# A change to a kernel

A Trainium2 kernel in raw Bass. Each change is traced through the code before it is run; then its result is given, and at the end why.

## The inputs

The reference program's inputs, by name, type and shape:

~~~text
x: float32 [4096, 256]
adj: float32 [4096, 4096]
L0_gnn_W: float32 [256, 256]
L0_gnn_b: float32 [256]
L1_gnn_W: float32 [256, 256]
~~~

## The kernel

This version passes the check below.

~~~python
from contextlib import ExitStack
import concourse.bass as bass
from concourse import mybir
P = 128
N = 4096
F = 256
T = N // P
PAIRS = T // 2
GT = 8
GROUPS = T // GT
WT = 16
SLOTS = GT // 2
KS = 8
CS = 4
KT = F // P
HALF = N // 2
BITS = 32
G = F + 2
F32 = mybir.dt.float32
F32R = mybir.dt.float32r
BF16 = mybir.dt.bfloat16
I32 = mybir.dt.int32
U8 = mybir.dt.uint8
U16 = mybir.dt.uint16
U32 = mybir.dt.uint32
ALU = mybir.AluOpType
ACT = mybir.ActivationFunctionType
LN_EPS = 1e-5
EPS = 1e-10
ATANH_MAX = 0.99999988079071044921875
SERIES_BELOW = 0.25
SERIES = [1.0 / (2 * n + 1) for n in range(9)]
def adj_resnorm(nc, x, adj, w0, bias, w1, out):
    x_rows = x.rearrange("(k w c) f -> w k (c f)", k=KS, c=CS)
    out_rows = out.rearrange("(k w c) f -> k w (c f)", k=KS, c=CS)
    adj_rows = adj.rearrange("(k w c) j -> k c w j", k=KS, c=CS)
    with ExitStack() as ctx:
        def sb(name, shape, dt):
            return ctx.enter_context(nc.sbuf_tensor(name, shape, dt))
        def psum(name, shape, dt):
            return ctx.enter_context(nc.psum_tensor(name, shape, dt))
        def sem(name):
            return ctx.enter_context(nc.semaphore(name))
        feats = sb("feats", [P, T, 2, G], F32R)
        bits = sb("bits", [P, 2, N], U16)
        nodes = sb("nodes", [P, T, F], F32)
        wide = sb("wide", [P, T * G], F32)
        planes = sb("planes", [P, BITS, 2 * P], U16)
        pass0 = sb("pass0", [P, BITS * 2 * P], U16)
        ones_zeros = sb("ones_zeros", [P, 2, BITS, P], F32R)
        w0_sb = sb("w0_sb", [P, KT, F], F32)
        w1_sb = sb("w1_sb", [P, KT, F], F32)
        bias_sb = sb("bias_sb", [P, F], F32)
        ident = sb("ident", [P, P], F32)
        ones_bf = sb("ones_bf", [P, 1], BF16)
        junk = sb("junk", [P, F], F32)
        junk2 = sb("junk2", [P, F], F32)
        stats = sb("stats", [P, GT, 6], F32)
        moments = sb("moments", [P, GT, 2], F32)
        rows_of = {n: sb(n, [P, T], F32) for n in (
            "inv_deg", "mean", "ratio", "mx_ss", "nom_ss", "u_ss")}
        small = {n: sb(n, [P, T], F32) for n in (
            "half", "neg_half", "rstd", "x_norm", "v0", "v1", "v2", "v3", "arg", "fun", "atanh", "gamma1", "scale",
            "ss", "den", "alpha", "mx_norm", "inv_den", "coef", "length", "warm")}
        spread = sb("spread", [P, GROUPS, 2, GT], F32)
        roots = sb("roots", [P, GROUPS, 2, GT], F32)
        exponents = sb("exponents", [P, 2, GT], F32)
        below = sb("below", [P, T], U32)
        mask = pass0[:, 0:N].bitcast(U8).rearrange("p (b j) -> p b j", b=2)
        mask_words = pass0[:, 0:N].bitcast(I32).rearrange("p (b j) -> p b j", b=2)
        colsum = pass0[:, N:N + N // 2].bitcast(I32)
        colsum_bytes = pass0[:, N:N + N // 2].bitcast(U8)
        fold4 = pass0[:, 6144:7168].bitcast(I32)
        fold2 = pass0[:, 7168:7680].bitcast(I32)
        packed = pass0[:, 7680:8192].bitcast(I32).rearrange("p (b j) -> p b j", b=2)
        packed_f32 = pass0[:, 7680:8192].bitcast(F32).rearrange("p (b j) -> p b j", b=2)
        planes_of = [planes[:, :, :], pass0[:, :].rearrange("p (s i) -> p s i", s=BITS)]
        scratch = planes[:, :, :].rearrange("p b i -> p (b i)")
        xT = scratch[:, 0:2 * 2 * F].bitcast(F32).rearrange("p (b f) -> p b f", b=2)
        hid = scratch[:, 4 * F:8 * F].bitcast(F32).rearrange("p (b f) -> p b f", b=2)
        x_ring = nodes[:, 0:2 * CS, :]
        counts = pass0[:, 0:N].bitcast(BF16)
        x1_ring = pass0[:, 0:N].bitcast(F32).rearrange("p (b f) -> p b f", b=GT)
        x1T = pass0[:, 6144:7168].bitcast(F32).rearrange("p (b f) -> p b f", b=2)
        chunks = wide[:, 0:4 * HALF].rearrange("p (q j) -> p q j", q=4)
        x_again = wide[:, 0:T * F].rearrange("p (t f) -> p t f", t=T)
        mx = x_again
        sums = wide[:, :].rearrange("p (t g) -> p t g", t=T)
        p_rows = psum("p_rows", [P, 2, 512], F32)
        p_dense = psum("p_dense", [P, 2, 512], F32)
        p_bits = psum("p_bits", [P, 512], F32)
        p_sums = psum("p_sums", [P, 2, 512], F32)
        p_deg = psum("p_deg", [P, 512], F32)
        w_landed = sem("w_landed")
        x_landed = [sem(f"x_landed{i}") for i in range(2)]
        xa_landed = [sem(f"xa_landed{i}") for i in range(GROUPS)]
        adj_landed = [sem(f"adj_landed{i}") for i in range(4)]
        const_ready = sem("const_ready")
        x_transposed = sem("x_transposed")
        xT_stored = sem("xT_stored")
        dense_done = sem("dense_done")
        split_step = sem("split_step")
        chunk_masked = sem("chunk_masked")
        fold_step = sem("fold_step")
        packed_ready = sem("packed_ready")
        bytes_counted = sem("bytes_counted")
        bits_transposed = sem("bits_transposed")
        bits_stored = sem("bits_stored")
        unpacked = sem("unpacked")
        converted = sem("converted")
        product_done = sem("product_done")
        sums_stored = sem("sums_stored")
        counts_ready = sem("counts_ready")
        deg_done = sem("deg_done")
        wait_passed = sem("wait_passed")
        x1_ready = sem("x1_ready")
        mx_stored = sem("mx_stored")
        feats_ready = sem("feats_ready")
        nom_ss_done = sem("nom_ss_done")
        hid_ready = sem("hid_ready")
        hi_done = sem("hi_done")
        step = sem("step")
        square_arg = sem("square_arg")
        pow_arg = sem("pow_arg")
        pow_done = sem("pow_done")
        act_arg = sem("act_arg")
        act_done = sem("act_done")
        warmed = sem("warmed")
        u_ss_done = sem("u_ss_done")
        rows_out = sem("rows_out")
        out_stored = sem("out_stored")
        block = ctx.enter_context(nc.Block())
        @block.sync
        def _(sp):
            sp.dma_start(w0_sb[:, :, :], w0.rearrange("(k p) n -> p k n", p=P)).then_inc(w_landed, 16)
            sp.dma_start(bias_sb[:, :], bias.rearrange("(a n) -> a n", a=1).broadcast_to((P, F))).then_inc(w_landed, 16)
            sp.dma_start(w1_sb[:, :, :], w1.rearrange("(k p) n -> p k n", p=P)).then_inc(w_landed, 16)
            with sp.Fori(0, KS) as k:
                for c in range(CS):
                    for h in range(2):
                        q = 2 * (c % 2) + h
                        sp.wait_ge(chunk_masked, 2 * CS * k + 2 * c + h + 1)
                        sp.dma_start(chunks[:, q, :], adj_rows[bass.ds(k, 1), c, :, h * HALF:(h + 1) * HALF])\
                            .then_inc(adj_landed[q], 16)
            for g in range(GROUPS):
                sp.wait_ge(chunk_masked, 4 + 2 * T - GROUPS + g + 1)
                sp.dma_start(x_again[:, GT * g:GT * (g + 1), :].rearrange("p (k c) f -> p k (c f)", c=CS),
                             x_rows[:, GT // CS * g:GT // CS * (g + 1), :]).then_inc(xa_landed[g], 16)
            with sp.Fori(0, GROUPS) as g:
                for h in range(2):
                    k = 2 * g + h
                    sp.wait_ge(rows_out, k + 1)
                    sp.dma_start(out_rows[bass.ds(k, 1), :, :],
                                 nodes[:, bass.ds(CS * k, CS), :].rearrange("p c f -> p (c f)"))\
                        .then_inc(out_stored, 16)
            sp.wait_ge(out_stored, 16 * KS)
        @block.gpsimd
        def _(pool):
            pool.memset(ident[:, :], 0.0).then_inc(const_ready, 1)
            pool.wait_ge(const_ready, 1)
            pool.affine_select(out=ident[:, :], in_=ident[:, :], compare_op=ALU.not_equal, fill=1.0, base=0,
                               pattern=[[-1, P]], channel_multiplier=1).then_inc(const_ready, 1)
            pool.memset(ones_bf[:, :], 1.0).then_inc(const_ready, 1)
            pool.memset(small["half"][:, :], 0.5)
            pool.memset(small["neg_half"][:, :], -0.5)
            pool.memset(exponents[:, 0, :], -0.5)
            pool.memset(exponents[:, 1, :], 0.5)
            pool.memset(colsum, 0)
            pool.memset(feats[:, :, 0, F + 1:G].bitcast(F32), 1.0)
            pool.memset(feats[:, :, 1, F + 1:G].bitcast(F32), 0.0).then_inc(const_ready, 1)
            pool.wait_ge(const_ready, 4)
            pool.sem_inc(bytes_counted, 2)
            with pool.Fori(0, PAIRS) as v:
                for b in range(2):
                    pool.wait_ge(chunk_masked, 4 + 4 * v + 2 * b + 2)
                    pool.wait_ge(bytes_counted, 2 + 2 * v + b)
                    pool.tensor_tensor(colsum, colsum, mask_words[:, b, :], ALU.add)\
                        .then_inc(bytes_counted, 1)
            def power(n, exponent, width):
                pool.wait_ge(pow_arg, n + 1)
                pool.tensor_tensor(small["v1"][:, 0:width], small["v0"][:, 0:width], exponent[:, 0:width], ALU.pow)\
                    .then_inc(pow_done, 1)
            for q in range(GROUPS):
                pool.wait_ge(pow_arg, q + 1)
                pool.tensor_tensor(roots[:, q, :, :], spread[:, q, :, :], exponents[:, :, :], ALU.pow)\
                    .then_inc(pow_done, 1)
            for q in range(T // WT):
                power(GROUPS + q, small["half"], WT)
            with pool.Fori(0, GROUPS) as g:
                power(GROUPS + T // WT + 3 * g, small["half"], 2 * GT)
                power(GROUPS + T // WT + 3 * g + 1, small["half"], GT)
                power(GROUPS + T // WT + 3 * g + 2, small["neg_half"], GT)
        @block.scalar
        def _(act):
            def load_x(k, par):
                act.dma_start(x_ring[:, par * CS:(par + 1) * CS, :].rearrange("p c f -> p (c f)"),
                              x_rows[:, bass.ds(k, 1), :]).then_inc(x_landed[par], 16)
            act.sem_inc(nom_ss_done, 1)
            act.sem_inc(u_ss_done, 1)
            act.sem_inc(warmed, 1)
            act.sem_inc(mx_stored, 4)
            load_x(0, 0)
            load_x(1, 1)
            def store_xT(n, b, dst=xT):
                act.wait_ge(x_transposed, n + 1)
                act.wait_ge(dense_done, n + 1)
                act.activation(dst[:, b, :], p_rows[:, b, 0:F], ACT.Copy).then_inc(xT_stored, 1)
            def high_part(n, b):
                act.wait_ge(hid_ready, 2 + n + 1)
                act.activation(feats[:, bass.ds(n, 1), 0, 0:F], hid[:, b, :], ACT.Copy).then_inc(hi_done, 1)
            def chunk(kk, last):
                for par in range(2):
                    for c in range(CS):
                        n = 8 * kk + 4 * par + c
                        if not (last and par == 1 and c == CS - 1):
                            store_xT(n + 1, (c + 1) % 2)
                        high_part(n, c % 2)
                        if c == CS - 2 and not last:
                            act.wait_ge(x_landed[par], 16 * (kk + 1))
                            load_x(2 * kk + 2 + par, par)
            def store_bits(v):
                act.wait_ge(bits_transposed, 2 + 2 * v + 2)
                act.activation(bits[:, :, bass.ds(2 * P * v, 2 * P)],
                               p_bits[:, 0:2 * P].bitcast(U16).rearrange("p (i h) -> p h i", h=2),
                               ACT.Copy).then_inc(bits_stored, 1)
            store_xT(0, 0)
            with act.Fori(0, KS // 4) as kk:
                chunk(kk, False)
            store_bits(0)
            for kk in range(KS // 4, KS // 2):
                chunk(kk, kk == KS // 2 - 1)
            def convert(v, b, buf=0):
                act.wait_ge(unpacked, v + 1)
                act.wait_ge(product_done, 2 * v + b + 1)
                act.activation(ones_zeros[:, b, :, :], planes_of[buf][:, :, b * P:(b + 1) * P], ACT.Copy)\
                    .then_inc(converted, 1)
            def store_sums(n, dst, src):
                act.wait_ge(product_done, 2 + n + 1)
                act.activation(dst, src, ACT.Copy).then_inc(sums_stored, 1)
            def store0(s, b):
                store_sums(2 * s + b, nodes[:, bass.ds(2 * s + b, 1), :], p_sums[:, b, 0:F])
            def store1(s, b):
                act.wait_ge(product_done, 2 + T + 2 * s + b + 1)
                act.wait_ge(nom_ss_done, 2 * s + b + 1)
                act.activation(junk[:, :], p_sums[:, b, 0:F], ACT.Square,
                               accum_out=rows_of["nom_ss"][:, bass.ds(2 * s + b, 1)]).then_inc(nom_ss_done, 1)
                act.wait_ge(nom_ss_done, 2 * s + b + 2)
                store_sums(T + 2 * s + b, sums[:, bass.ds(2 * s + b, 1), :], p_sums[:, b, 0:G])
            convert(0, 0)
            with act.Fori(0, PAIRS - 1) as s:
                convert(s, 1)
                store_bits(s + 1)
                convert(s + 1, 0)
                store0(s, 0)
                store0(s, 1)
            convert(PAIRS - 1, 1)
            store0(PAIRS - 1, 0)
            store0(PAIRS - 1, 1)
            def function(n, which, following, width=GT):
                act.wait_ge(act_arg, n + 1)
                act.activation(small["fun"][:, 0:width], small["arg"][:, 0:width], which).then_inc(act_done, 1)
                act.wait_ge(warmed, n + 1)
                act.activation(small["warm"][:, 0:1], small["half"][:, 0:1], following).then_inc(warmed, 1)
            def rows_of_group(q, served, last=False):
                for i in range(GT):
                    t = GT * q + i
                    b = i % 2
                    if not (last and i == GT - 1):
                        store_xT(T + t + 1, (b + 1) % 2, x1T)
                    act.wait_ge(dense_done, 2 + T + t + 1)
                    act.activation(mx[:, bass.ds(t, 1), :], p_dense[:, b, 0:F], ACT.Copy).then_inc(mx_stored, 1)
                    act.wait_ge(mx_stored, 4 + 2 * t)
                    act.activation(junk[:, :], p_dense[:, b, 0:F], ACT.Square,
                                   accum_out=rows_of["mx_ss"][:, bass.ds(t, 1)]).then_inc(mx_stored, 1)
                    if i in served:
                        function(*served[i])
            store_xT(T, 0, x1T)
            rows_of_group(0, {})
            rows_of_group(1, {})
            rows_of_group(2, {1: (0, ACT.Ln, ACT.Tanh, T)})
            rows_of_group(3, {3: (1, ACT.Tanh, ACT.Tanh, WT)}, last=True)
            convert(PAIRS, 0)
            function(T // WT, ACT.Tanh, ACT.Ln, WT)
            convert(PAIRS, 1)
            def functions(g, piece):
                base = 1 + T // WT + 4 * g
                if piece == 0:
                    function(base, ACT.Ln, ACT.Tanh)
                    function(base + 1, ACT.Tanh, ACT.Ln)
                if piece == 1:
                    function(base + 2, ACT.Ln, ACT.Tanh)
                if piece == 2:
                    act.wait_ge(square_arg, g + 1)
                    for i in range(GT):
                        t = GT * g + i
                        act.wait_ge(u_ss_done, t + 1)
                        act.activation(junk2[:, :], sums[:, bass.ds(t, 1), 0:F], ACT.Square,
                                       accum_out=rows_of["u_ss"][:, bass.ds(t, 1)]).then_inc(u_ss_done, 1)
                    function(base + 3, ACT.Tanh, ACT.Ln)
            def products(g, with_functions=True, first=False, last=False):
                for slot in range(SLOTS):
                    s = SLOTS * g + slot
                    if not (first and slot == 0):
                        convert(PAIRS + s, 1, slot % 2)
                    if with_functions and slot > 0:
                        functions(g - 1, slot - 1)
                    if not (last and slot == SLOTS - 1):
                        convert(PAIRS + s + 1, 0, (slot + 1) % 2)
                    store1(s, 0)
                    store1(s, 1)
            products(0, False, first=True)
            with act.Fori(1, GROUPS - 1) as g:
                products(g)
            products(GROUPS - 1, last=True)
            for piece in range(SLOTS - 1):
                functions(GROUPS - 1, piece)
        @block.tensor
        def _(pe):
            pe.sem_inc(dense_done, 2)
            pe.sem_inc(bits_transposed, 2)
            pe.sem_inc(product_done, 2)
            pe.wait_ge(const_ready, 4)
            pe.wait_ge(w_landed, 48)
            def transpose_rows(rows, b):
                for k in range(KT):
                    last = pe.transpose(p_rows[:, b, k * P:(k + 1) * P], rows[:, k * P:(k + 1) * P], ident[:, :])
                last.then_inc(x_transposed, 1)
            def dense(n, b, rows_T, w):
                pe.wait_ge(xT_stored, n + 1)
                for k in range(KT):
                    last = pe.matmul(p_dense[:, b, 0:F], rows_T[:, b, k * P:(k + 1) * P], w[:, k, :],
                                     start=(k == 0), stop=(k == KT - 1))
                last.then_inc(dense_done, 1)
            def features(kk, last=False):
                for c in range(2 * CS):
                    if c % CS == CS - 1 and not (last and c > CS):
                        nxt = (c + 1) // CS % 2
                        pe.wait_ge(x_landed[nxt], 16 * (kk + (2 if nxt == 0 else 1)))
                    if not (last and c == 2 * CS - 1):
                        transpose_rows(x_ring[:, (c + 1) % (2 * CS), :], (c + 1) % 2)
                    pe.wait_ge(hid_ready, 2 * CS * kk + c + 1)
                    dense(2 * CS * kk + c, c % 2, xT, w0_sb)
            def transpose_bits(v):
                pe.wait_ge(packed_ready, 2 * v + 2)
                pe.wait_ge(bits_stored, v + 1)
                for b in range(2):
                    pe.transpose(p_bits[:, b * P:(b + 1) * P], packed_f32[:, b, :], ident[:, :])\
                        .then_inc(bits_transposed, 1)
            pe.wait_ge(x_landed[0], 16)
            transpose_rows(x_ring[:, 0, :], 0)
            with pe.Fori(0, KS // 4) as kk:
                features(kk)
            transpose_bits(0)
            for kk in range(KS // 4, KS // 2):
                features(kk, last=kk == KS // 2 - 1)
            def product_part(b, width, tiles):
                for t in tiles:
                    plane = 8 * (t % CS) + t // CS
                    for part in range(2):
                        last = pe.matmul(p_sums[:, b, 0:width], ones_zeros[:, b, plane, :],
                                         feats[:, t, part, 0:width],
                                         start=(t == 0 and part == 0),
                                         stop=(t == T - 1 and part == 1))
                return last
            def product(n, b, width):
                pe.wait_ge(converted, n + 1)
                pe.wait_ge(sums_stored, n + 1)
                product_part(b, width, range(T)).then_inc(product_done, 1)
            pe.wait_ge(split_step, 2 + T)
            with pe.Fori(0, PAIRS - 2) as s:
                transpose_bits(s + 1)
                for b in range(2):
                    product(2 * s + b, b, F)
            transpose_bits(PAIRS - 1)
            product(T - 4, 0, F)
            pe.wait_ge(counts_ready, 1)
            by_tile = counts.rearrange("p (k w c) -> p k w c", k=KS, c=CS)
            for k in range(KS):
                for c in range(CS):
                    last = pe.matmul(p_deg[:, CS * k + c:CS * k + c + 1], by_tile[:, k, :, c], ones_bf[:, :],
                                     start=True, stop=True)
            last.then_inc(deg_done, 1)
            product(T - 3, 1, F)
            product(T - 2, 0, F)
            product(T - 1, 1, F)
            def x1_dense(q, last=False):
                for i in range(GT):
                    t = GT * q + i
                    if not (last and i == GT - 1):
                        pe.wait_ge(x1_ready, t + 2)
                        transpose_rows(x1_ring[:, (i + 1) % GT, :], (i + 1) % 2)
                    pe.wait_ge(mx_stored, 2 * t + 2)
                    dense(T + t, i % 2, x1T, w1_sb)
            pe.wait_ge(x1_ready, 1)
            transpose_rows(x1_ring[:, 0, :], 0)
            with pe.Fori(0, GROUPS - 1) as q:
                x1_dense(q)
            x1_dense(GROUPS - 1, last=True)
            for first, end in ((0, WT), (WT, T - GT), (T - GT, T)):
                for b in range(2):
                    if first == 0:
                        pe.wait_ge(converted, T + b + 1)
                        pe.wait_ge(sums_stored, T + b + 1)
                    pe.wait_ge(feats_ready, end)
                    last = product_part(b, G, range(first, end))
                    if end == T:
                        last.then_inc(product_done, 1)
            with pe.Fori(1, PAIRS) as s:
                for b in range(2):
                    product(T + 2 * s + b, b, G)
        @block.vector
        def _(dve):
            dve.sem_inc(chunk_masked, 4)
            dve.sem_inc(hid_ready, 2)
            dve.sem_inc(split_step, 2)
            dve.sem_inc(bits_stored, 1)
            dve.sem_inc(sums_stored, 2)
            dve.wait_ge(w_landed, 48)
            def split(n, b):
                lo = feats[:, bass.ds(n, 1), 1, 0:F]
                hi = feats[:, bass.ds(n, 1), 0, 0:F]
                dve.wait_ge(hi_done, n + 1)
                dve.tensor_tensor(lo, hid[:, b, :], hi.bitcast(F32), ALU.subtract).then_inc(split_step, 1)
            def hidden(n, b):
                dve.wait_ge(dense_done, 2 + n + 1)
                dve.wait_ge(split_step, n + 1)
                dve.tensor_tensor(hid[:, b, :], p_dense[:, b, 0:F], bias_sb[:, :], ALU.add).then_inc(hid_ready, 1)
            def mask_half(v, b, h):
                if h == 0:
                    dve.wait_ge(bytes_counted, 2 * v + b + 1)
                dve.wait_ge(adj_landed[2 * b + h], 16 * (v + 1))
                dve.tensor_scalar(mask[:, b, h * HALF:(h + 1) * HALF], chunks[:, 2 * b + h, :], 0.0, None,
                                  ALU.not_equal).then_inc(chunk_masked, 1)
            def fold(v, b):
                n = 2 * v + b
                words = mask_words[:, b, :]
                dve.wait_ge(chunk_masked, 4 + 2 * n + 2)
                dve.scalar_tensor_tensor(out=fold4, in0=words[:, 512:1024], scalar=4, in1=words[:, 0:512],
                                         op0=ALU.logical_shift_left, op1=ALU.bitwise_or).then_inc(fold_step, 1)
                dve.wait_ge(fold_step, 2 * n + 1)
                dve.scalar_tensor_tensor(out=fold2, in0=fold4[:, 256:512], scalar=2, in1=fold4[:, 0:256],
                                         op0=ALU.logical_shift_left, op1=ALU.bitwise_or).then_inc(fold_step, 1)
                dve.wait_ge(fold_step, 2 * n + 2)
                dve.wait_ge(bits_transposed, n + 1)
                dve.scalar_tensor_tensor(out=packed[:, b, :], in0=fold2[:, 128:256], scalar=1, in1=fold2[:, 0:128],
                                         op0=ALU.logical_shift_left, op1=ALU.bitwise_or).then_inc(packed_ready, 1)
            def pack(v, b):
                mask_half(v, b, 0)
                mask_half(v, b, 1)
                fold(v, b)
            def unpack(v, rows):
                dve.wait_ge(bits_stored, 1 + v + 1)
                unpack_rows(v, rows)
            def unpack_rows(v, rows, buf=0, ahead=1):
                if not isinstance(v, int) or v > 0:
                    dve.wait_ge(converted, 2 * (v - ahead + 1))
                for h in range(2):
                    for s in range(16):
                        last = dve.tensor_scalar(planes_of[buf][:, 16 * h + s, :], bits[:, h, rows], s, 1,
                                                 ALU.logical_shift_right, ALU.bitwise_and)
                last.then_inc(unpacked, 1)
            with dve.Fori(0, 2) as v:
                hidden(T // 2 * v, 0)
                for i in range(T // 2):
                    n = T // 2 * v + i
                    if i < T // 2 - 1:
                        hidden(n + 1, (i + 1) % 2)
                    split(n, i % 2)
                    if i % 8 == 1:
                        mask_half(v, i // 8, 0)
                    if i % 8 == 4:
                        mask_half(v, i // 8, 1)
                    if i % 8 == 6:
                        fold(v, i // 8)
            dve.wait_ge(split_step, 2 + T)
            unpack(0, bass.ds(0, 2 * P))
            with dve.Fori(0, PAIRS - 2) as s:
                pack(s + 2, 0)
                unpack(s + 1, bass.ds(2 * P * (s + 1), 2 * P))
                pack(s + 2, 1)
            dve.wait_ge(bytes_counted, 2 + T)
            dve.tensor_copy(counts, colsum_bytes).then_inc(counts_ready, 1)
            unpack(PAIRS - 1, bass.ds(2 * P * (PAIRS - 1), 2 * P))
            class Steps:
                base, made = 0, 0
            def link(ins):
                Steps.made += 1
                ins.then_inc(step, 1)
                dve.wait_ge(step, Steps.base + Steps.made)
            def settle():
                dve.sem_inc(wait_passed, 1)
            class Asked:
                pow, act = 0, 0
            class Rows:
                width = T
            def sm(n):
                return small[n][:, 0:Rows.width]
            def ts(dst, a, s1, s2, op0, op1=None):
                if op1 is None:
                    link(dve.tensor_scalar(sm(dst), sm(a), s1, None, op0))
                else:
                    link(dve.tensor_scalar(sm(dst), sm(a), s1, s2, op0, op1))
            def tt(dst, a, b, op=ALU.mult):
                link(dve.tensor_tensor(sm(dst), sm(a), sm(b), op))
            def recip(dst, a):
                link(dve.reciprocal(sm(dst), sm(a)))
            def power(meanwhile=lambda: None):
                dve.sem_inc(pow_arg, 1)
                Asked.pow += 1
                meanwhile()
                dve.wait_ge(pow_done, Asked.pow)
                settle()
            def ask_function():
                dve.sem_inc(act_arg, 1)
                Asked.act += 1
            def await_function():
                dve.wait_ge(act_done, Asked.act)
                settle()
            def norm_of(dst, sum_of_squares, meanwhile=lambda: None):
                ts("v0", sum_of_squares, EPS * EPS, None, ALU.max)
                power(meanwhile)
                link(dve.tensor_copy(sm(dst), sm("v1")))
            def norm_from(dst, factor, length):
                tt("v2", factor, length)
                link(dve.scalar_tensor_tensor(out=sm("v2"), in0=sm("v2"), scalar=-1.0, in1=sm("v2"), op0=ALU.mult,
                                              op1=ALU.max))
                ts(dst, "v2", EPS, None, ALU.max)
            def atanh_of(a, meanwhile=lambda: None):
                ts("v1", a, ATANH_MAX, None, ALU.min)
                ts("v2", "v1", -1.0, 1.0, ALU.mult, ALU.add)
                ts("v3", "v1", 1.0, None, ALU.add)
                recip("v2", "v2")
                tt("arg", "v3", "v2")
                ask_function()
                tt("v2", "v1", "v1")
                ts("v3", "v2", SERIES[-1], None, ALU.mult)
                for c in SERIES[-2:0:-1]:
                    link(dve.scalar_tensor_tensor(out=sm("v3"), in0=sm("v3"), scalar=c, in1=sm("v2"), op0=ALU.add,
                                                  op1=ALU.mult))
                link(dve.scalar_tensor_tensor(out=sm("v3"), in0=sm("v3"), scalar=SERIES[0], in1=sm("v1"), op0=ALU.add,
                                              op1=ALU.mult))
                link(dve.tensor_scalar(below[:, 0:Rows.width], sm("v1"), SERIES_BELOW, None, ALU.is_lt))
                meanwhile()
                await_function()
                ts("atanh", "fun", 0.5, None, ALU.mult)
                settle()
                link(dve.copy_predicated(sm("atanh"), below[:, 0:Rows.width], sm("v3")))
            def row(t):
                return nodes[:, bass.ds(t, 1), :].rearrange("p a f -> p (a f)")
            def stats_of(q, residual):
                for i in range(GT):
                    last = residual(GT * q + i)
                link(last)
                settle()
                for i in range(GT):
                    last = dve.bn_stats(stats[:, i, :], row(GT * q + i))
                link(last)
                settle()
                for i in range(GT):
                    last = dve.bn_aggr(moments[:, i, :], stats[:, i, :])
                link(last)
            dve.wait_ge(deg_done, 1)
            link(dve.reciprocal(rows_of["inv_deg"][:, :], p_deg[:, 0:T]))
            def residual0(g):
                dve.wait_ge(xa_landed[g], 16)
                dve.wait_ge(sums_stored, 2 + GT * (g + 1))
                stats_of(g, lambda t: dve.scalar_tensor_tensor(
                    out=row(t), in0=row(t), scalar=rows_of["inv_deg"][:, bass.ds(t, 1)],
                    in1=x_again[:, bass.ds(t, 1), :].rearrange("p a f -> p (a f)"), op0=ALU.mult, op1=ALU.add))
                dve.tensor_scalar(spread[:, g, 1, :], moments[:, :, 1], float(F), 1e-38, ALU.mult,
                                  ALU.max)
                link(dve.tensor_scalar(spread[:, g, 0, :], moments[:, :, 1], LN_EPS, None, ALU.add))
                group = bass.ds(GT * g, GT)
                link(dve.tensor_copy(rows_of["mean"][:, group], moments[:, :, 0]))
                dve.sem_inc(pow_arg, 1)
            def x1_row(t, dst):
                return dve.tensor_scalar(dst, row(t), rows_of["mean"][:, bass.ds(t, 1)],
                                         roots[:, t // GT, 0, t % GT:t % GT + 1], ALU.subtract, ALU.mult)
            def x1_rows(q, half):
                dve.wait_ge(pow_done, q + 1)
                if q > 0:
                    dve.wait_ge(x_transposed, T + GT * (q - 1) + (half + 1) * GT // 2)
                settle()
                for i in range(half * GT // 2, (half + 1) * GT // 2):
                    x1_row(GT * q + i, x1_ring[:, i, :]).then_inc(x1_ready, 1)
            def x1_lengths():
                by_group = small["x_norm"][:, :].rearrange("p (g i) -> p g i", g=GROUPS)
                link(dve.tensor_tensor(by_group, roots[:, :, 1, :], roots[:, :, 0, :], ALU.mult))
                ts("x_norm", "x_norm", EPS, None, ALU.max)
                atanh_of("x_norm", lambda: unpack_rows(PAIRS, bass.ds(0, 2 * P)))
                recip("v1", "x_norm")
                link(dve.tensor_tensor(rows_of["ratio"][:, :], sm("v1"), sm("atanh"), ALU.mult))
            def weigh(q, meanwhile=lambda: None):
                group = bass.ds(WT * q, WT)
                dve.wait_ge(mx_stored, 4 + 2 * WT * (q + 1))
                settle()
                link(dve.tensor_copy(sm("ss"), rows_of["mx_ss"][:, group]))
                norm_of("mx_norm", "ss", meanwhile)
                link(dve.tensor_tensor(sm("arg"), sm("mx_norm"), rows_of["ratio"][:, group], ALU.mult))
                ask_function()
                ts("v2", "mx_norm", EPS, None, ALU.is_gt)
                recip("v1", "mx_norm")
                tt("v2", "v1", "v2")
                await_function()
                tt("v1", "fun", "v2")
                tt("v2", "v1", "v1")
                tt("v2", "v2", "ss")
                ts("v2", "v2", -1.0, 1.0, ALU.mult, ALU.add)
                recip("v2", "v2")
                ts("v2", "v2", 2.0, 1e-15, ALU.mult, ALU.max)
                tt("scale", "v1", "v2")
                for i in range(WT):
                    last = dve.tensor_scalar(feats[:, bass.ds(WT * q + i, 1), 0, 0:F], mx[:, bass.ds(WT * q + i, 1), :],
                                             small["scale"][:, i:i + 1], None, ALU.mult)
                link(last)
                ts("gamma1", "v2", 1.0, None, ALU.subtract)
                link(dve.tensor_scalar(feats[:, group, 0, F], sm("gamma1"), 1.0, None, ALU.mult))
                link(dve.tensor_tensor(feats[:, group, 1, F], sm("gamma1"), feats[:, group, 0, F].bitcast(F32),
                                       ALU.subtract))
            def low_parts(q):
                for i in range(WT):
                    t = WT * q + i
                    dve.scalar_tensor_tensor(
                        out=feats[:, bass.ds(t, 1), 1, 0:F], in0=mx[:, bass.ds(t, 1), :],
                        scalar=small["scale"][:, i:i + 1], in1=feats[:, bass.ds(t, 1), 0, 0:F].bitcast(F32),
                        op0=ALU.mult, op1=ALU.subtract).then_inc(feats_ready, 1)
            def in_loop(body, first, end, steps, powers, functions):
                base, pows, acts = Steps.base + Steps.made, Asked.pow, Asked.act
                with dve.Fori(first, end) as q:
                    Steps.base, Steps.made = base + steps * (q - first), 0
                    Asked.pow, Asked.act = pows + powers * (q - first), acts + functions * (q - first)
                    body(q)
                    assert Steps.made <= steps, Steps.made
                    if Steps.made < steps:
                        dve.sem_inc(step, steps - Steps.made)
                turns = end - first
                Steps.base, Steps.made = base + steps * turns, 0
                Asked.pow, Asked.act = pows + powers * turns, acts + functions * turns
            Rows.width = GT
            residual0(0)
            residual0(1)
            x1_rows(0, 0)
            x1_rows(0, 1)
            residual0(2)
            x1_rows(1, 0)
            x1_rows(1, 1)
            residual0(3)
            x1_rows(2, 0)
            x1_rows(2, 1)
            Asked.pow = GROUPS
            dve.wait_ge(pow_done, GROUPS)
            Rows.width = T
            x1_lengths()
            Rows.width = WT
            def last_x1_rows():
                x1_rows(3, 0)
                x1_rows(3, 1)
            weigh(0, last_x1_rows)
            weigh(1, lambda: low_parts(0))
            low_parts(1)
            Rows.width = GT
            def midpoint(g):
                dve.wait_ge(sums_stored, 2 + T + GT * (g + 1))
                dve.wait_ge(nom_ss_done, 1 + GT * (g + 1))
                settle()
                group = bass.ds(GT * g, GT)
                dve.tensor_copy(sm("ss"), rows_of["nom_ss"][:, group])
                dve.tensor_copy(sm("alpha"), sums[:, group, F + 1])
                link(dve.tensor_copy(sm("den"), sums[:, group, F]))
                ts("v0", "den", 0.0, None, ALU.is_ge)
                ts("v0", "v0", 2.0, -1.0, ALU.mult, ALU.add)
                link(dve.scalar_tensor_tensor(out=sm("v1"), in0=sm("den"), scalar=-1.0, in1=sm("den"), op0=ALU.mult,
                                              op1=ALU.max))
                ts("v1", "v1", EPS, None, ALU.max)
                tt("v1", "v1", "v0")
                recip("inv_den", "v1")
                tt("v2", "inv_den", "inv_den")
                tt("v2", "v2", "ss")
                ts("v2", "v2", -1.0, 1.0, ALU.mult, ALU.add)
                ts("v0", "v2", EPS, None, ALU.max)
                link(dve.tensor_scalar(small["v0"][:, GT:2 * GT], sm("ss"), 1e-38, None, ALU.max))
                power()
                link(dve.tensor_copy(sm("length"), small["v1"][:, GT:2 * GT]))
                ts("v1", "v1", 1.0, None, ALU.add)
                recip("v1", "v1")
                tt("coef", "inv_den", "v1")
                norm_from("x_norm", "coef", "length")
                atanh_of("x_norm")
                tt("arg", "atanh", "alpha")
                ask_function()
                recip("v1", "x_norm")
                tt("coef", "coef", "v1")
                await_function()
                tt("coef", "coef", "fun")
            def rectified(g):
                norm_from("x_norm", "coef", "length")
                atanh_of("x_norm")
                recip("v1", "x_norm")
                tt("v1", "v1", "atanh")
                tt("coef", "coef", "v1")
                for i in range(GT):
                    nom = sums[:, bass.ds(GT * g + i, 1), 0:F]
                    last = dve.tensor_scalar(nom, nom, small["coef"][:, i:i + 1], 0.0, ALU.mult, ALU.max)
                last.then_inc(square_arg, 1)
            def mapped(g):
                dve.wait_ge(u_ss_done, 1 + GT * (g + 1))
                settle()
                link(dve.tensor_copy(sm("v2"), rows_of["u_ss"][:, bass.ds(GT * g, GT)]))
                norm_of("arg", "v2")
                ask_function()
                recip("v2", "arg")
                await_function()
                tt("coef", "fun", "v2")
                stats_of(g, residual_of(g))
                link(dve.tensor_scalar(sm("v0"), moments[:, :, 1], LN_EPS, None, ALU.add))
                power()
                link(dve.tensor_copy(sm("rstd"), sm("v1")))
            def residual_of(g):
                turns = iter(range(GT))
                return lambda t: dve.scalar_tensor_tensor(
                    out=row(t), in0=sums[:, bass.ds(t, 1), 0:F].rearrange("p a f -> p (a f)"),
                    scalar=small["coef"][:, (i := next(turns)):i + 1], in1=row(t), op0=ALU.mult, op1=ALU.add)
            def last_norm(g):
                for i in range(GT):
                    last = dve.tensor_scalar(row(GT * g + i), row(GT * g + i), moments[:, i, 0:1],
                                             small["rstd"][:, i:i + 1], ALU.subtract, ALU.mult)
                    if i % CS == CS - 1:
                        last.then_inc(rows_out, 1)
            pieces = [midpoint, rectified, mapped, last_norm]
            def unpack_for(g, slot):
                s = SLOTS * g + slot + 2
                unpack_rows(PAIRS + s, bass.ds(2 * P * s, 2 * P), slot % 2, 2)
            def group_turn(g, last=False):
                for slot in range(SLOTS):
                    if not (last and slot >= SLOTS - 2):
                        unpack_for(g, slot)
                    pieces[slot](g - 1)
            unpack_rows(PAIRS + 1, bass.ds(2 * P, 2 * P), 1, 2)
            for slot in range(SLOTS):
                unpack_for(0, slot)
                for i in range(GT):
                    last = x1_row(GT * slot + i, row(GT * slot + i))
            link(last)
            in_loop(group_turn, 1, GROUPS - 1, 96, 3, 4)
            group_turn(GROUPS - 1, last=True)
            for piece in pieces:
                piece(GROUPS - 1)
_INS = ["x", "adj", "L0_gnn_W", "L0_gnn_b", "L1_gnn_W"]
def kernel(**inputs):
    import numpy as _np
    import concourse.bacc as _bacc
    from concourse import mybir as _mybir
    from concourse.bass_utils import run_bass_kernel_spmd as _run
    nc = _bacc.Bacc("TRN2", target_bir_lowering=False, num_devices=1, dynamic_dma_scratch_size=512)
    arrays, args = {}, []
    for name in _INS:
        a = _np.ascontiguousarray(inputs[name])
        arrays[f"in_{name}_dram"] = a
        args.append(nc.dram_tensor(f"in_{name}_dram", a.shape, _mybir.dt.from_np(a.dtype), kind="ExternalInput").ap())
    args.append(nc.dram_tensor("out_0_dram", (N, F), F32, kind="ExternalOutput").ap())
    adj_resnorm(nc, *args)
    r = _run(nc, [arrays], core_ids=[0])
    return r.results[0]["out_0_dram"]
~~~

## The check

Each version is built for the chip and then run in the instruction-level simulator with its race detector on. The run must end, and the outputs must be finite and agree with the reference within bounds. A version can fail by a data race, a semaphore race, a deadlock, NaN or inf, wrong values, a read of memory that it has not written, or a refusal by the build. The simulator fills memory that was never written with NaN and refuses most reads of bytes that still belong to an earlier tile.

## Change 1, to the kernel above

~~~diff
--- before.py
+++ after.py
@@ -8,6 +8,7 @@
 PAIRS = T // 2
 GT = 8
 GROUPS = T // GT
+RING = 4
 WT = 16
 SLOTS = GT // 2
 KS = 8
@@ -75,10 +76,9 @@
         packed = pass0[:, 7680:8192].bitcast(I32).rearrange("p (b j) -> p b j", b=2)
         packed_f32 = pass0[:, 7680:8192].bitcast(F32).rearrange("p (b j) -> p b j", b=2)
         planes_of = [planes[:, :, :], pass0[:, :].rearrange("p (s i) -> p s i", s=BITS)]
-        scratch = planes[:, :, :].rearrange("p b i -> p (b i)")
-        xT = scratch[:, 0:2 * 2 * F].bitcast(F32).rearrange("p (b f) -> p b f", b=2)
-        hid = scratch[:, 4 * F:8 * F].bitcast(F32).rearrange("p (b f) -> p b f", b=2)
-        x_ring = nodes[:, 0:2 * CS, :]
+        x_ring = nodes[:, 0:RING * CS, :]
+        xT = nodes[:, RING * CS:RING * CS + 2, :]
+        hid = nodes[:, RING * CS + 2:RING * CS + 4, :]
         counts = pass0[:, 0:N].bitcast(BF16)
         x1_ring = pass0[:, 0:N].bitcast(F32).rearrange("p (b f) -> p b f", b=GT)
         x1T = pass0[:, 6144:7168].bitcast(F32).rearrange("p (b f) -> p b f", b=2)
@@ -92,7 +92,7 @@
         p_sums = psum("p_sums", [P, 2, 512], F32)
         p_deg = psum("p_deg", [P, 512], F32)
         w_landed = sem("w_landed")
-        x_landed = [sem(f"x_landed{i}") for i in range(2)]
+        x_landed = [sem(f"x_landed{i}") for i in range(RING)]
         xa_landed = [sem(f"xa_landed{i}") for i in range(GROUPS)]
         adj_landed = [sem(f"adj_landed{i}") for i in range(4)]
         const_ready = sem("const_ready")
@@ -199,8 +199,8 @@
             act.sem_inc(u_ss_done, 1)
             act.sem_inc(warmed, 1)
             act.sem_inc(mx_stored, 4)
-            load_x(0, 0)
-            load_x(1, 1)
+            for par in range(RING):
+                load_x(par, par)
             def store_xT(n, b, dst=xT):
                 act.wait_ge(x_transposed, n + 1)
                 act.wait_ge(dense_done, n + 1)
@@ -208,32 +208,33 @@
             def high_part(n, b):
                 act.wait_ge(hid_ready, 2 + n + 1)
                 act.activation(feats[:, bass.ds(n, 1), 0, 0:F], hid[:, b, :], ACT.Copy).then_inc(hi_done, 1)
-            def chunk(kk, last):
-                for par in range(2):
+            def chunks_of_x(kk, pars, load=True, last=False):
+                for par in pars:
                     for c in range(CS):
-                        n = 8 * kk + 4 * par + c
-                        if not (last and par == 1 and c == CS - 1):
-                            store_xT(n + 1, (c + 1) % 2)
+                        n = CS * (RING * kk + par) + c
+                        if not (last and par == RING - 1 and c >= CS - 2):
+                            store_xT(n + 2, c % 2)
                         high_part(n, c % 2)
-                        if c == CS - 2 and not last:
+                        if c == CS - 2 and load:
                             act.wait_ge(x_landed[par], 16 * (kk + 1))
-                            load_x(2 * kk + 2 + par, par)
+                            load_x(RING * (kk + 1) + par, par)
+            def convert(v, b, buf=0):
+                act.wait_ge(unpacked, v + 1)
+                act.wait_ge(product_done, 2 * v + b + 1)
+                act.activation(ones_zeros[:, b, :, :], planes_of[buf][:, :, b * P:(b + 1) * P], ACT.Copy)\
+                    .then_inc(converted, 1)
             def store_bits(v):
                 act.wait_ge(bits_transposed, 2 + 2 * v + 2)
                 act.activation(bits[:, :, bass.ds(2 * P * v, 2 * P)],
                                p_bits[:, 0:2 * P].bitcast(U16).rearrange("p (i h) -> p h i", h=2),
                                ACT.Copy).then_inc(bits_stored, 1)
             store_xT(0, 0)
-            with act.Fori(0, KS // 4) as kk:
-                chunk(kk, False)
+            store_xT(1, 1)
+            chunks_of_x(0, range(RING))
             store_bits(0)
-            for kk in range(KS // 4, KS // 2):
-                chunk(kk, kk == KS // 2 - 1)
-            def convert(v, b, buf=0):
-                act.wait_ge(unpacked, v + 1)
-                act.wait_ge(product_done, 2 * v + b + 1)
-                act.activation(ones_zeros[:, b, :, :], planes_of[buf][:, :, b * P:(b + 1) * P], ACT.Copy)\
-                    .then_inc(converted, 1)
+            chunks_of_x(1, range(3), load=False)
+            convert(0, 0)
+            chunks_of_x(1, range(3, RING), load=False, last=True)
             def store_sums(n, dst, src):
                 act.wait_ge(product_done, 2 + n + 1)
                 act.activation(dst, src, ACT.Copy).then_inc(sums_stored, 1)
@@ -246,7 +247,6 @@
                                accum_out=rows_of["nom_ss"][:, bass.ds(2 * s + b, 1)]).then_inc(nom_ss_done, 1)
                 act.wait_ge(nom_ss_done, 2 * s + b + 2)
                 store_sums(T + 2 * s + b, sums[:, bass.ds(2 * s + b, 1), :], p_sums[:, b, 0:G])
-            convert(0, 0)
             with act.Fori(0, PAIRS - 1) as s:
                 convert(s, 1)
                 store_bits(s + 1)
@@ -332,14 +332,17 @@
                                      start=(k == 0), stop=(k == KT - 1))
                 last.then_inc(dense_done, 1)
             def features(kk, last=False):
-                for c in range(2 * CS):
-                    if c % CS == CS - 1 and not (last and c > CS):
-                        nxt = (c + 1) // CS % 2
-                        pe.wait_ge(x_landed[nxt], 16 * (kk + (2 if nxt == 0 else 1)))
-                    if not (last and c == 2 * CS - 1):
-                        transpose_rows(x_ring[:, (c + 1) % (2 * CS), :], (c + 1) % 2)
-                    pe.wait_ge(hid_ready, 2 * CS * kk + c + 1)
-                    dense(2 * CS * kk + c, c % 2, xT, w0_sb)
+                for par in range(RING):
+                    for c in range(CS):
+                        n = CS * (RING * kk + par) + c
+                        final = last and par == RING - 1
+                        if c == CS - 1 and not final:
+                            nxt = (par + 1) % RING
+                            pe.wait_ge(x_landed[nxt], 16 * (kk + (2 if nxt == 0 else 1)))
+                        if not (final and c == CS - 1):
+                            transpose_rows(x_ring[:, (CS * par + c + 1) % (RING * CS), :], (c + 1) % 2)
+                        pe.wait_ge(hid_ready, n + 1)
+                        dense(n, c % 2, xT, w0_sb)
             def transpose_bits(v):
                 pe.wait_ge(packed_ready, 2 * v + 2)
                 pe.wait_ge(bits_stored, v + 1)
@@ -348,11 +351,9 @@
                         .then_inc(bits_transposed, 1)
             pe.wait_ge(x_landed[0], 16)
             transpose_rows(x_ring[:, 0, :], 0)
-            with pe.Fori(0, KS // 4) as kk:
-                features(kk)
+            features(0)
             transpose_bits(0)
-            for kk in range(KS // 4, KS // 2):
-                features(kk, last=kk == KS // 2 - 1)
+            features(1, last=True)
             def product_part(b, width, tiles):
                 for t in tiles:
                     plane = 8 * (t % CS) + t // CS
@@ -459,21 +460,20 @@
                         last = dve.tensor_scalar(planes_of[buf][:, 16 * h + s, :], bits[:, h, rows], s, 1,
                                                  ALU.logical_shift_right, ALU.bitwise_and)
                 last.then_inc(unpacked, 1)
-            with dve.Fori(0, 2) as v:
-                hidden(T // 2 * v, 0)
-                for i in range(T // 2):
-                    n = T // 2 * v + i
-                    if i < T // 2 - 1:
-                        hidden(n + 1, (i + 1) % 2)
-                    split(n, i % 2)
-                    if i % 8 == 1:
-                        mask_half(v, i // 8, 0)
-                    if i % 8 == 4:
-                        mask_half(v, i // 8, 1)
-                    if i % 8 == 6:
-                        fold(v, i // 8)
-            dve.wait_ge(split_step, 2 + T)
-            unpack(0, bass.ds(0, 2 * P))
+            hidden(0, 0)
+            for n in range(T):
+                if n < T - 1:
+                    hidden(n + 1, (n + 1) % 2)
+                split(n, n % 2)
+                v, i = n // (T // 2), n % (T // 2)
+                if i % 8 == 3:
+                    mask_half(v, i // 8, 0)
+                if i % 8 == 5:
+                    mask_half(v, i // 8, 1)
+                if i % 8 == 7:
+                    fold(v, i // 8)
+                if n == 20:
+                    unpack(0, bass.ds(0, 2 * P))
             with dve.Fori(0, PAIRS - 2) as s:
                 pack(s + 2, 0)
                 unpack(s + 1, bass.ds(2 * P * (s + 1), 2 * P))
~~~

### Trace

1. The diff, hunk by hunk.
 - `RING = 4` is added.
 - `x_ring` becomes `nodes[:, 0:16]`, `xT` becomes `nodes[:, 16:18]`, `hid` becomes `nodes[:, 18:20]`. `xT` and `hid` no longer alias `planes`.
 - `x_landed` grows to four semaphores, and four loads are issued at the start.
 - ACT: `chunk` becomes `chunks_of_x`, `store_xT` runs two rows ahead, `convert` is defined earlier, and `convert(0, 0)` moves before the last four rows.
 - PE: `features` covers 16 rows per call. The order is `features(0)`, `transpose_bits(0)`, `features(1, last=True)`.
 - DVE: the two-turn loop is flattened to 32 rows. Mask halves move to i%8 = 3 and 5, `fold` moves to i%8 = 7, `unpack(0)` moves to n = 20, and the `split_step` wait before it is removed.

2. Space and build. No tensor changes size, since the three views lie inside `nodes` (32 rows, 20 used). Two semaphores are added to about fifty, below the 256 on the core, of which some are reserved. The views have the same F32 dtype and all are SBUF, legal for PE reads and for ACT and DVE accesses. `bass.ds` with a plain integer was already used by the old static tail calls. Nothing here suggests a refusal.

3. Does any aggregation store hit the new `hid` or `xT` rows too early? `store0(0,0)` writes `nodes` row 0 after `product_done` reaches 3. The first product follows `pe.wait_ge(split_step, 2 + T)`, so all 32 splits have read `hid`. Every high part precedes its split, and all dense matmuls precede the products on PE. Rows 16 to 19 are written only at s = 8 and 9. Closed by that wait.

4. Ring reload. In slot par, at c = 2, n = 4par+2, `store_xT(n + 2)` waits for `x_transposed >= n + 3 = 4par + 5`. That covers transposes of rows 0 through 4par+4, so rows 4par to 4par+3 have been read. The wait on `x_landed[par]` for 16 orders the semaphore's next DMA. No overwrite is open.

5. `xT` and `p_rows`. `store_xT(m)` waits `dense_done >= m + 1`. With two presets that means dense(m-2) is finished, the last reader of slot m%2. PE writes row m+1 into `p_rows` after dense(m-1), which waited for `xT_stored >= m`, so store m-1 has already left that bank. Both rings are ordered.

6. Steady rows in mid-call, for example n = 5. ACT does `store_xT(7)`, needing row 7 transposed. PE transposes row 7 before dense(6), after dense(5). Dense(5) needs xT 5 and `hid_ready >= 6`, meaning hidden(3). None of these needs high_part(5). DVE runs hidden(6), needing dense(6): this needs xT 6 (stored at n = 4) and hidden(4). Then split(5) needs high_part(5), which follows `store_xT(7)`. No cycle in mid-call.

7. The call boundary at 16 rows. PE's last trip of `features(0)` is par = 3, c = 3, n = 15: it transposes row 16 and then runs dense(15). `dense_done` is then 2 + 16 = 18, and `x_transposed` is 17. Next comes `transpose_bits(0)`, whose first line is `pe.wait_ge(packed_ready, 2 * v + 2)`, a wait for 2.

8. Who raises `packed_ready` to 2? DVE's startup increments preset `chunk_masked`, `hid_ready`, `split_step`, `bits_stored` and `sums_stored`, not `packed_ready`. Only `fold` raises it. With `if i % 8 == 7`, fold(0,0) is at n = 7 and fold(0,1) at n = 15 (v = 0, i = 15). So the second increment comes after what DVE issues at n = 15.

9. What does DVE issue at n = 15 before fold? `if n < T - 1: hidden(n + 1, ...)` issues hidden(16), with `dve.wait_ge(dense_done, 2 + n + 1)` for row 16, that is 19. The available value is 18. The nineteenth increment belongs to dense(16), the first dense of `features(1)`, which PE issues after `transpose_bits(0)`. PE waits for `packed_ready` 2, and DVE waits for `dense_done` 19 before it can do fold(0,1). That is a closed cycle.

10. Could the previous arrangement's conditions still break it? The old loop issued `hidden(n + 1)` only when `i < T // 2 - 1`, so at i = 15 it did not look across the half, and fold(·,1) sat at i = 14. Both separations are gone: the new guard is `n < T - 1`, and 15 < 31 holds. Each engine executes its waits in program order, so nothing later on either queue can release it.

11. ACT at the same boundary. At n = 15, `chunks_of_x(0, ...)` calls `store_xT(17, 1)`, since `last` is False. It waits for `x_transposed >= 18`, the transpose of row 17. PE does that in `features(1)` at n = 16, again after `transpose_bits(0)`. high_part(15) follows this store, and split(15), which precedes fold(0,1), needs `hi_done >= 16`. A second cycle holds even without hidden(16).

12. Earlier mask work, to see whether anything fails first. `mask_half(0,0,·)` at n = 3 and 5 waits for `bytes_counted >= 1` (preset 2) and `adj_landed`. Fold(0,0) at n = 7 waits `chunk_masked >= 6`, and its three steps are linked by `fold_step`. Mask b = 1 is made at n = 11 and 13. Pool's colsum add waits for `chunk_masked` and its own count. All ordered.

13. Later places. `unpack(0)` at n = 20 waits `bits_stored >= 2`, which ACT's `store_bits(0)` after row 15 would supply, and `planes` no longer holds `hid`, so the removed wait protected nothing else there. `convert(0, 0)` before rows 28 to 31 waits for `unpacked` 1, produced at n = 20. These would hold but are not reached.

14. Weighing. Data accesses in the first sixteen rows are ordered, and no build rule is met. The cycle of steps 7 to 9, doubled by step 11, is met on every schedule because it rests only on program order and counts. The forecast is that PE, DVE and ACT stall at row 15/16 for ever.

Verdict before the run: it deadlocks (chance of passing: 2 in 100).

### Result

The version deadlocked.

~~~text
DeadlockException: Deadlock detected!
simulate(): machine quiescent with 5 timeline(s) still parked — deadlock:
  Core 0: DVE waits for PE, PE waits for DVE.
  The program has branches, so an instruction said to be still to come may never run.
  Core 0: DVE is stuck at I-2586 (EventSemaphore, just before kernel.py:428): dense_done (Sem116) is 18 and must be >= 19. PE I-1461 (Matmult, kernel.py:331) would add 1, but comes 7 instructions after I-1453, where PE is stuck; 31 more instructions would add to it.
  Core 0: PE is stuck at I-1453 (EventSemaphore, just before kernel.py:350): packed_ready (Sem120) is 1 and must be >= 2. DVE I-2596 (TensorScalarPtr, kernel.py:446) would add 1, but comes 6 instructions after I-2586, where DVE is stuck; 4 more instructions would add to it.
  Core 0: SP is stuck at I-4773 (FusedRegOps, just before kernel.py:143): chunk_masked (Sem118) is 8 and must be >= 9. DVE I-2619 (TensorScalarPtr, kernel.py:433) would add 1, but comes 20 instructions after I-2586, where DVE is stuck; 7 more instructions would add to it.
  Core 0: PL is stuck at I-4785 (FusedRegOps, just before kernel.py:177): chunk_masked (Sem118) is 8 and must be >= 10. DVE I-2619 (TensorScalarPtr, kernel.py:433) would add 1, but comes 20 instructions after I-2586, where DVE is stuck; 7 more instructions would add to it.
  Core 0: ACT is stuck at I-353 (EventSemaphore, just before kernel.py:207): x_transposed (Sem114) is 17 and must be >= 18. PE I-1457 (Matmult, kernel.py:326) would add 1, but comes 4 instructions after I-1453, where PE is stuck; 30 more instructions would add to it.
~~~

## Trying a fix

Steps 7 to 9 and 11 found this fault: DVE parks with `dense_done` 18 of 19, PE with `packed_ready` 1 of 2, ACT with `x_transposed` 17 of 18. The line `if i % 8 == 7:` is at fault. Fold(0,1) must follow work that PE reaches before `transpose_bits(0)`.

~~~diff
--- before.py
+++ after.py
@@ -471,5 +471,5 @@
                 if i % 8 == 5:
                     mask_half(v, i // 8, 1)
-                if i % 8 == 7:
+                if i % 8 == 6:
                     fold(v, i // 8)
                 if n == 20:
~~~

At n = 14, fold(0,1) follows only hidden(15) and split(14). These need dense(15) and high_part(14), whose `store_xT(16, 0)` needs row 16 transposed; PE does both inside `features(0)`. Both mask halves are made by n = 13. No wait, count or buffer changes. The risk is a race the deadlock hid after row 15, at the earlier `unpack(0)` or `convert(0, 0)`; the counts there order every access found, so passing is likely. Chance of passing: 91 in 100.

The patched version passed the check.

The pass confirms that the patch cures the cycle, with no race behind it in the simulator; the patched version was not run on a chip. It gives up only the later place of the folds, all four of which move one row earlier. By the code's order, `transpose_bits(0)` could instead move on PE to between dense(16) and dense(18); no run tested that.

## Why change 1 failed

The rule is that a queue does not pass an unmet wait, so queues hang when the increments they lack lie behind one another's unmet waits and nothing else supplies them. It comes from the code's order and the message. Before the change, the fold at i = 14 and the guard `i < T // 2 - 1` kept the second fold ahead of any row of the next half. A chip with these waits would hang too (not run).

The trace in hindsight. Steps 7 to 9 decided it, and the message bears them out. ACT's line confirms the wait that step 11 names. That split(15) would close a second cycle through it follows from the code, since DVE stopped at hidden(16), before that split. The patched version has neither cycle. Its pass also supports steps 3 to 6 and 13 for the simulator, as those lines are unchanged: the rings in `nodes`, `unpack(0)` at n = 20 and the early `convert(0, 0)`.

To carry over. When a loop with a guard at its end is flattened and work is moved inside it, compare the last producer call another engine waits for with the look-ahead waits issued before it, and count whether their increments come before or after that engine's own wait.
